# A change to a kernel

A Trainium2 kernel in raw Bass. Each change is traced through the code before it is run; then its result is given, and at the end why.

## The inputs

The reference program's inputs, by name, type and shape:

~~~text
L0_attn_x: float32 [8, 1024, 512]
L0_attn_Wd_q_w: float32 [512, 256]
L0_attn_Wd_q_b: float32 [256]
L0_attn_Wu_q_w: float32 [256, 512]
L0_attn_Wu_q_b: float32 [512]
L0_attn_Wq_r_w: float32 [256, 512]
L0_attn_Wq_r_b: float32 [512]
L0_attn_Wk_r_w: float32 [512, 512]
L0_attn_Wk_r_b: float32 [512]
L0_attn_Wd_kv_w: float32 [512, 256]
L0_attn_Wd_kv_b: float32 [256]
L0_attn_Wu_k_w: float32 [256, 512]
L0_attn_Wu_k_b: float32 [512]
L0_attn_Wu_v_w: float32 [256, 512]
L0_attn_Wu_v_b: float32 [512]
L0_attn_Wo_w: float32 [512, 512]
L0_attn_Wo_b: float32 [512]
L0_ffn_W_r: float32 [512, 512]
L0_ffn_W_k: float32 [512, 512]
L0_ffn_W_v: float32 [512, 512]
L0_ffn_mu_r: float32 [512]
L0_ffn_mu_k: float32 [512]
~~~

## The kernel

This version passes the check below. Parts that the changes do not touch are left out, as marked.

~~~python
import itertools
from contextlib import ExitStack
import concourse.bass as bass
from concourse import mybir
F32 = mybir.dt.float32
F32R = mybir.dt.float32r
ALU = mybir.AluOpType
ACT = mybir.ActivationFunctionType
AX = mybir.AxisListType.X
B, S, D, H = 8, 1024, 512, 16
DL = 256
HD = D // H
P = 128
FC = D // P
LC = DL // P
HG = P // HD
NG = B * FC
CH = 512
TPC = CH // P
CPB = S // CH
# ... lines 21 to 25 left out
def is_first(c):
    return type(c) is int and c == 0
def fold_block(nc, sem, t, w, att, drams, x_v, x_in, x_loaded, ln):
    (wdq_d, wdkv_d, wuq_d, wqr_d, wuk_d, wuv_d, wkr_d, bdq_d, bdkv_d, buq_d, bqr_d, buk_d, bkr_d, buv_d,
     cos_d, sin_d, ident_d) = drams
    with ExitStack() as ctx:
        def sb(name, shape, dt=F32):
            return ctx.enter_context(nc.sbuf_tensor(name, shape, dt))
# ... lines 34 to 69 left out
        stats, mv, rstd, minus_half = (ln[k] for k in ("stats", "mv", "rstd", "minus_half"))
        ln_step, rstd_done, normed, transposed, xhi_done, xlo_done, half_set = (
# ... lines 72 to 240 left out
NQ = S // CH
QT = CH // P
ROWS = 3 * HD
MR = 4
# ... lines 245 to 249 left out
USE = (tiles(0, 0, HALF_TILES) + tiles(1, 0, UNIT_TILES) + [(0, HALF_TILES, 0)]
       + tiles(1, UNIT_TILES, HALF_TILES) + [(1, HALF_TILES, 0)])
USES = len(USE)
STEPS = USES
ROWS_AT = [USE.index((half, HALF_TILES, 0)) for half in range(2)]
BANK = [(sum(j < HALF_TILES for _, j, _ in USE[:u]) + (USE[u][1] == HALF_TILES)) % MR for u in range(USES)]
# ... lines 256 to 261 left out
def slot_buffers(sb, r, margin=0):
# ... lines 263 to 277 left out
            "bo": sb("bo", [P, D]), "gate3": sb("gate3", [P, D])}
# ... lines 279 to 283 left out
def raw_weights2(sb):
    return [sb("early_inverse", [P, B - 1, SC]), sb("raw_skip2", [P, FC * D - (B - 1) * SC])] + [sb(f"raw_{k}", [P, FC, D]) for k in "kr"]
def mix_start(buffers, small, raw, inverse, own, sem):
    return {
        **{k: buffers[k][:] for k in ("o_hi", "o_lo", "x_in", "bo", "gate3", "relu")},
        "o_in": own("o_in", [P, FC, CH]),
        "w_hi": {k: buffers[f"w_{k}_hi"][:] for k in "ok"},
        "w_lo": {k: buffers[f"w_{k}_lo"][:] for k in "okr"},
        "w_raw": {k: a[:] for k, a in zip("okr", raw)},
        "sums": buffers["relu"][:].rearrange("p r t -> p (r t)")[:, 0:(B - 1) * SC].rearrange("p (b c) -> p b c", b=B - 1),
        "inverse": inverse[:],
# ... lines 295 to 301 stand in the diff
        "o_stored": [sem(f"o_stored{q}") for q in range(NQ)],
        "l_stored": [sem(f"l_stored{q}") for q in range(NQ)],
# ... lines 304 to 316 stand in the diff
def load_group(sp, att, scratch, n, r):
    qh_d, ql_d, kh_d, kl_d, v_d = scratch
    for part, src in enumerate((qh_d, ql_d, qh_d)):
        for qc in range(NQ):
            sp.dma_start(att["q"][r][part * HD:(part + 1) * HD, qc, :, :].bitcast(F32),
                         src[n, :, qc * CH:(qc + 1) * CH].rearrange("(a p) t -> p a t", p=HD)).then_inc(att["loaded"][r], 16)
    for part, src in enumerate((kh_d, kh_d, kl_d)):
        sp.dma_start(att["k"][r][part * HD:(part + 1) * HD, :, :].bitcast(F32),
                     src[n].rearrange("(a p) t -> p a t", p=HD)).then_inc(att["loaded"][r], 16)
    sp.dma_start(att["v"][r][:], v_d[n]).then_inc(att["v_loaded"][r], 16)
def max_product(nc, pe, att, banks, ident, m, r, loads, u):
    half, j, kc = USE[u]
    bank = banks[BANK[u]]
    if EARLIER[u] >= 0 or not is_first(m):
        pe.wait_ge(att["m_read"], m * USES + EARLIER[u] + 1)
    if j == HALF_TILES:
        pe.wait_ge(att["m_rows"], m * 2 + half + 1)
        nc.tensor.transpose(bank[0:HALF_TILES, 0:P], att["row_max"][:, half, :], ident[:]).then_inc(att["m_scored"], 1)
        return
    if u == 0:
        pe.wait_ge(att["loaded"][r], 16 * LOADS * loads)
# ... lines 338 to 340 left out
def max_reduce(nc, dve, att, banks, m, u):
    half, j, kc = USE[u]
    bank = banks[BANK[u]]
    part_max, row_max, neg_max = att["part_max"], att["row_max"], att["neg_max"]
    dve.wait_ge(att["m_scored"], m * USES + u + 1)
    if j == HALF_TILES:
        if half == 1 or not is_first(m):
            dve.wait_ge(att["m_stacked"][1 - half], 16 * (m + half))
        nc.vector.tensor_scalar(neg_max[:, :], bank[0:HALF_TILES, 0:P], -1.0, None,
                                ALU.mult).then_inc(att["m_read"], 1)
# ... lines 351 to 360 left out
def project_block(nc, sem, held, t, w, x_v, x_in, x_loaded, ln, att, grouped, scratch):
# ... lines 362 to 366 left out
    RING = 4
# ... lines 368 to 371 left out
    with ExitStack() as ctx:
        def sb(name, shape, dt=F32):
            return ctx.enter_context(nc.sbuf_tensor(name, shape, dt))
# ... lines 375 to 377 left out
        stats, mv, rstd, minus_half = (ln[k] for k in ("stats", "mv", "rstd", "minus_half"))
# ... lines 379 to 387 left out
        rotated_too = ctx.enter_context(nc.psum_tensor("ps_rotated", [P, 2, CH], F32))
        ps_t = [turned[:, i, :] for i in range(TR)]
        ps_r = rotated_too[:, 0, :]
        ps_m = [two[:, i, :] for two in (turned, rotated_too) for i in range(2)]
        ps_p = [ctx.enter_context(nc.psum_tensor(f"ps_p{i}", [P, CH], F32)) for i in range(RING)]
        ln_step, rstd_done, normed, transposed, xhi_done, xlo_done = (
# ... lines 394 to 590 left out
        def _(dve):
            def statistics(c, par, loads):
                dve.wait_ge(x_loaded[par], 16 * loads)
                x = x_in[par]
                for s in range(TPC):
                    v = nc.vector.bn_stats(stats[:, s, :], x[:, s, :])
                v.then_inc(ln_step, 1)
                dve.wait_ge(ln_step, c * 3 + 1)
                dve.sem_inc(held, 1)
                for s in range(TPC):
                    v = nc.vector.bn_aggr(mv[:, s, :], stats[:, s, :])
                v.then_inc(ln_step, 1)
                dve.wait_ge(ln_step, c * 3 + 2)
                nc.vector.tensor_scalar(rstd[:, :], mv[:, :, 1], EPS, None, ALU.add).then_inc(ln_step, 1)
# ... lines 605 to 687 left out
def attend_block(nc, sem, held, t, att, scratch, o_d, l_s, inv_d, slot2, mix, x_v, wo_d, wr_d, wk_d, bo_d, mur_d, muk_d):
    KB = 2
    ROUNDS = KT // KB
    UNITS = NQ * ROUNDS
    UT = KB * HG
    TILES = UNITS * UT
    SR = 3
    PR = 3
# ... lines 696 to 698 left out
    RUN = TILES + NQ
    L_AT = 2 * UT
    HALF_RUN = ROUNDS * UT + 1
    assert RUN % SR == 0 and R3 * UNITS % PR == 0
    def is_last(n):
        return type(n) is int and n == NG - 1
    def place(e):
        return e + (e >= L_AT) + (e >= L_AT + ROUNDS * UT)
    def l_place(n, qc):
        return RUN if is_last(n) and qc == NQ - 1 else L_AT + (qc + 1) * HALF_RUN
    def taken(n, v):
# ... lines 710 to 715 stand in the diff
        l_d = l_s.rearrange("(n a) t -> n a t", a=HG)
        ctx.enter_context(nc.sbuf_tensor("slot1_place", [P, SLOT], F32, side="right"))
        group_views(att, slot2)
        qs, ks, vt, ones = att["q"], att["k"], att["v"], att["ones"]
        loaded, v_loaded, m_scored, m_read, m_stacked = (att[k] for k in ("loaded", "v_loaded", "m_scored", "m_read", "m_stacked"))
        probs = sb("probs", [P, PR, KB, HG, CH])
        pairs = sb("pairs", [P, ROUNDS, HG, CH])
        o_sb = sb("o_sb", [P, NQ, CH])
        l_sb = sb("l_sb", [P, NQ, CH])
# ... lines 725 to 730 stand in the diff
        pv_done = sem("pv_done")
        pair_done = sem("pair_done")
# ... lines 733 to 738 left out
        def rounds(step):
            for n in range(NG):
                step(n // R3, n % R3, n)
        @block.sync
        def _(sp):
            def store_o(n, qc):
                sp.wait_ge(o_out, n * NQ + qc + 1)
                sp.sem_inc(held, 1)
                sp.dma_start(o_d[n, :, qc * CH:(qc + 1) * CH], o_sb[:, qc, :]).then_inc(o_stored[qc], 16)
            def store_l(n, qc):
                sp.wait_ge(exped, taken(n, l_place(n, qc)))
                sp.sem_inc(held, 1)
                sp.dma_start(l_d[n, :, qc * CH:(qc + 1) * CH], l_sb[0:P - HD + 1:HD, qc, :]).then_inc(l_stored[qc], 16)
            def load_weight(k, src):
                sp.dma_start(mix["w_raw"][k], src.rearrange("(c p) n -> p c n", p=P)).then_inc(mix["w_loaded"][k], 16)
# ... lines 754 to 761 left out
            def first_chunk_of_the_mix():
                load_weight("o", wo_d)
# ... lines 764 to 777 stand in the diff
                    load_group(sp, att, scratch, n + 2, (r + 2) % R3)
                elif n + 2 == NG:
                    weights_of_the_mix()
                else:
                    first_chunk_of_the_mix()
# ... lines 783 to 795 stand in the diff
            for r in range(1, R3):
                sp.dma_start(ks[r][ROWS:ROWS + 1, :, :].bitcast(F32),
                             ks[0][ROWS:ROWS + 1, :, :].bitcast(F32)).then_inc(rows_set, 16)
            rounds(step)
            store_o(NG - 1, 1)
            store_l(NG - 1, 1)
        SPREAD = [[1] * UT + [0] for _ in range(UNITS)]
        SPREAD[ROUNDS][UT] = 1
        SPREAD[UNITS - 1][UT] = 1
# ... lines 805 to 810 stand in the diff
                v = place(u * UT + x)
                if u == 0 and x == 0 and type(n) is int and n == 1:
# ... lines 813 to 821 stand in the diff
                if u == 0:
                    pe.wait_ge(v_loaded[r], 16 * (i + 1))
                if w == 0 and not (is_first(n) and qc == 0):
                    pe.wait_ge(o_out, n * NQ + qc)
                pe.wait_ge(exped, taken(n, place(u * UT + UT - 1)))
                for k in range(KB):
                    kt = w * KB + k
                    for a in range(HG):
                        m = nc.tensor.matmul(ps_o[a * HD:(a + 1) * HD, :], vt[r][:, kt, a * HD:(a + 1) * HD],
                                             probs[:, (r * UNITS + u) % PR, k, a, :], start=kt == 0, stop=kt == KT - 1)
# ... lines 832 to 838 stand in the diff
                    elif k == 0:
                        pe.wait_ge(joined, 16 * (n * NQ + qc + 1))
# ... lines 841 to 852 stand in the diff
                        nc.tensor.matmul(l[a * HD:(a + 1) * HD, :], ones[:, :], pairs[:, w, a, :], start=w == 0, stop=False)
                pv(n, i, r, UNITS - 1)
                for k in range(KB):
                    for a in range(HG):
                        m = nc.tensor.matmul(l[a * HD:(a + 1) * HD, :], ones[:, :], probs[:, (r * UNITS + UNITS - 1) % PR, k, a, :],
                                             start=False, stop=k == KB - 1)
                m.then_inc(sum_done, SUMS)
            def step(i, r, n):
                r1 = (r + 1) % R3
                i1 = i + 1 if r1 == 0 else i
                todo = [] if is_last(n) else list(range(STEPS))
# ... lines 864 to 884 left out
        def _(act):
            def take_o(n, qc):
                act.wait_ge(pv_done, n * UNITS + (qc + 1) * ROUNDS)
                if not is_first(n):
                    act.wait_ge(o_stored[qc], 16 * n)
                nc.scalar.copy(o_sb[:, qc, :], ps_o[:, :]).then_inc(o_out, 1)
            def take_l(n, qc):
                v = l_place(n, qc)
# ... lines 893 to 899 stand in the diff
                        take_o(n, 0)
                    if u == ROUNDS + 2:
                        take_l(n, 0)
                    if u == 1 and not is_first(n):
                        take_o(n - 1, 1)
                    if u == 2 and not is_first(n):
                        take_l(n - 1, 1)
                    if u >= PR or not is_first(n):
                        act.wait_ge(pv_done, n * UNITS + u - PR + 1)
                        qc, w = divmod(u - PR, ROUNDS)
# ... lines 910 to 916 stand in the diff
                    take_l(n, 1)
            rounds(step)
        @block.gpsimd
        def _(pool):
            def step(i, r, n):
                if is_last(n):
                    return
                for u in range(UNITS):
                    qc, w = divmod(u, ROUNDS)
                    h = n * NQ + qc
                    if not (is_first(n) and qc == 0):
# ... lines 928 to 935 left out
                    pool.wait_ge(exped, taken(n, place(u * UT + UT - 1)))
                    nc.gpsimd.tensor_tensor(pairs[:, w, :, :], probs[:, (r * UNITS + u) % PR, 0, :, :], probs[:, (r * UNITS + u) % PR, 1, :, :],
                                            ALU.add).then_inc(pair_done, 1)
                    if w == 1:
                        pool.wait_ge(pair_done, h * ADDS + 2)
                        nc.gpsimd.dma_start(pairs[:, 1, :, :], pairs[:, 0, :, :], accum_op=ALU.add).then_inc(joined, 16)
                    if w == 3:
                        pool.wait_ge(pair_done, h * ADDS + 4)
                        nc.gpsimd.tensor_tensor(pairs[:, 3, :, :], pairs[:, 2, :, :], pairs[:, 3, :, :],
                                                ALU.add).then_inc(pair_done, 1)
            rounds(step)
        @block.vector
        def _(dve):
            def step(i, r, n):
                def weight_high(k):
                    dve.wait_ge(mix["w_loaded"][k], 16)
                    nc.vector.tensor_copy(mix["w_hi"][k], mix["w_raw"][k]).then_inc(mix["w_split_hi"], 1)
                def weight_low(k, split):
                    dve.wait_ge(mix["w_split_hi"], split)
                    nc.vector.tensor_tensor(mix["w_lo"][k], mix["w_raw"][k], mix["w_hi"][k], ALU.subtract).then_inc(mix["w_split_lo"], 1)
                def pair(u):
                    qc, w = divmod(u, ROUNDS)
                    h = n * NQ + qc
                    if w == 0 and qc == 0:
                        dve.wait_ge(joined, 16 * h)
                        dve.wait_ge(pair_done, h * ADDS)
                    elif w == 0:
                        dve.wait_ge(joined_last, 1)
                    elif w == 1:
                        dve.wait_ge(sum_done, (h - 1) * SUMS + 1)
                    elif w == 3:
                        dve.wait_ge(sum_done, h * SUMS)
                    dve.wait_ge(exped, taken(n, place(u * UT + UT - 1)))
                    nc.vector.tensor_tensor(pairs[:, w, :, :], probs[:, (r * UNITS + u) % PR, 0, :, :], probs[:, (r * UNITS + u) % PR, 1, :, :],
                                            ALU.add).then_inc(pair_done, 1)
                def pair_onto(w, h, done):
                    dve.wait_ge(pair_done, h * ADDS + w + 1)
                    nc.vector.tensor_tensor(pairs[:, w, :, :], pairs[:, w - 1, :, :], pairs[:, w, :, :], ALU.add).then_inc(done, 1)
# ... lines 974 to 979 left out
                pair(0)
                pair(1)
                pair_onto(1, n * NQ, joined_last)
                pair(2)
                dve.wait_ge(mix["inv_stored"], 16)
                weight_high("o")
                pair(3)
# ... lines 987 to 1001 stand in the diff
def mix_block(nc, sem, held, t, mix, x_v, o_d, l_d, inv_d, wv_d, out_d):
    RELU = 2
    with ExitStack() as ctx:
        def sb(name, shape, dt=F32):
            return ctx.enter_context(nc.sbuf_tensor(name, shape, dt))
        w_hi = {**mix["w_hi"], **{k: sb(f"mix_w_{k}_hi", [P, FC, D], F32R)[:] for k in "rv"}}
        w_lo = {**mix["w_lo"], "v": sb("mix_w_v_lo", [P, FC, D], F32R)[:]}
        bo, mu_r, mu_k, x_in = mix["bo"], mix["mu_r"], mix["mu_k"], mix["x_in"]
        o_in, o_hi, o_lo = mix["o_in"], mix["o_hi"], mix["o_lo"]
        xk_hi = sb("xk_hi", [P, FC, CH], F32R)
        xk_lo = sb("xk_lo", [P, FC, CH], F32R)
        xr_hi = sb("xr_hi", [P, FC, CH], F32R)
        xr_lo = sb("xr_lo", [P, FC, CH], F32R)
        ka_hi = sb("ka_hi", [P, FC, CH], F32R)
        ka_lo = sb("ka_lo", [P, FC, CH], F32R)
        xs = [sb(f"xs{i}", [P, TPC, D]) for i in range(2)]
# ... lines 1018 to 1024 stand in the diff
        xT = [sb(f"xT{i}", [P, FC, CH + 1]) for i in range(2)]
        stats, mv, rstd, minus_half = (mix[k] for k in ("stats", "mv", "rstd", "minus_half"))
        ps_t = [ctx.enter_context(nc.psum_tensor(f"mix_t{i}", [P, CH], F32)) for i in range(FC)]
        ps_p = [ctx.enter_context(nc.psum_tensor(f"mix_p{i}", [P, CH], F32)) for i in range(TPC)]
        w_loaded, small_loaded, w_split_hi, w_split_lo = (mix[k] for k in ("w_loaded", "small_loaded", "w_split_hi", "w_split_lo"))
        l_loaded, inv_done, inv_stored = (mix[k] for k in ("l_loaded", "inv_done", "inv_stored"))
        x_loaded, o_loaded, inv_loaded = (mix[k] for k in ("x_loaded", "o_loaded", "inv_loaded"))
        o_div, oh_done, ol_done = (mix[k] for k in ("o_div", "oh_done", "ol_done"))
        xb_done = sem("xb_done")
        wo_done = sem("wo_done")
        x1_done = sem("x1_done")
        ln_step = sem("mix_ln_step")
# ... lines 1037 to 1052 left out
        xrh_done = sem("xrh_done")
        xrl_done = sem("xrl_done")
# ... lines 1055 to 1061 left out
        v_done = sem("mix_v_done")
        gated = sem("gated")
        out_done = sem("out_done")
# ... lines 1065 to 1073 stand in the diff
            with eng.Fori(1, last_i) as i:
                body(i, False)
# ... lines 1076 to 1089 stand in the diff
            def body(i, last):
                for par in range(CPB):
                    c = i * CPB + par
                    if not last:
                        sp.wait_ge(wo_done, c * TPC + 2 * TPC)
                        sp.sem_inc(held, 1)
# ... lines 1096 to 1101 stand in the diff
                        for s in range(TPC):
                            sp.wait_ge(out_done, c * TPC + s + 1)
# ... lines 1104 to 1112 left out
        def _(pe):
# ... lines 1114 to 1123 left out
            def project(c):
                pe.wait_ge(ol_done, c + 1)
                for s in range(TPC):
                    if type(c) is not int or c >= 2:
                        pe.wait_ge(gated, (c - 2) * TPC + s + 1)
                    by_token(s, o_hi, o_lo, "o").then_inc(wo_done, 1)
            def transposes(c):
                pe.wait_ge(normed, c + 1)
                for f in range(FC):
                    if not is_first(c):
# ... lines 1134 to 1137 left out
            def body(i, last):
                for par in range(CPB):
                    c = i * CPB + par
                    more = not (last and par == CPB - 1)
                    if more:
# ... lines 1143 to 1149 stand in the diff
                        else:
                            pe.wait_ge(gated, (c - 1) * TPC + g + 1)
                        gs = slice(g * P, (g + 1) * P)
# ... lines 1153 to 1166 stand in the diff
            pe.wait_ge(w_split_lo, 1)
            project(0)
# ... lines 1169 to 1171 left out
        def _(act):
            def weights_high(k):
                act.wait_ge(w_loaded[k], 16)
                nc.scalar.copy(w_hi[k], w_raw[k]).then_inc(w_split_hi, 1)
            def o_high(c):
                act.wait_ge(o_div, c + 1)
                if not is_first(c):
                    act.wait_ge(wo_done, c * TPC)
                nc.scalar.copy(o_hi[:], o_in[:]).then_inc(oh_done, 1)
            def x_T(c, par, batch):
                for f in range(FC):
# ... lines 1183 to 1189 left out
                    nc.scalar.copy(xT[par][:, f, 1:CH + 1], ps_t[f][:, :]).then_inc(xT_done, 1)
            def quarter_highs(c, par, seen):
                if not is_first(c):
                    act.wait_ge(k_done, c * FC)
                for f in range(FC):
                    act.wait_ge(*((xk_done, c + 1) if f == FC - 1 else (quarter_mixed, seen + f + 1)))
                    nc.scalar.copy(xk_hi[:, f, :], xT[1 - par][:, f, 1:CH + 1]).then_inc(xkh_done if f == FC - 1 else quarter_hi, 1)
# ... lines 1197 to 1199 left out
                nc.scalar.copy(xr_hi[:], diff[:]).then_inc(xrh_done, 1)
            def highs(c):
# ... lines 1202 to 1204 left out
                nc.scalar.copy(xk_hi[:], mixed[:]).then_inc(xkh_done, 1)
# ... lines 1206 to 1208 left out
                nc.scalar.copy(xr_hi[:], diff[:]).then_inc(xrh_done, 1)
            def body(i, last):
                for par in range(CPB):
                    c = i * CPB + par
                    more = not (last and par == CPB - 1)
                    def square_hi(g):
# ... lines 1215 to 1217 left out
                        nc.scalar.copy(ka_hi[:, g, :], relu[:, g % RELU, :]).then_inc(kah_done, 1)
                    for g in range(FC):
# ... lines 1220 to 1222 left out
                        nc.scalar.activation(relu[:, g % RELU, :], ps_p[g][:, :], ACT.Relu).then_inc(relu_done, 1)
# ... lines 1224 to 1226 left out
                    for s in range(TPC):
                        act.wait_ge(r_done, c * TPC + s + 1)
                        if s == 0 and not is_first(c):
                            act.wait_ge(out_stored, 32 * c)
                        nc.scalar.activation(gate[s], ps_p[s][:, :], ACT.Sigmoid).then_inc(gate_done, 1)
                    if more:
                        x_T(c + 1, 1 - par, i + par)
                        if not (last and par == CPB - 2):
                            o_high(c + 2)
                        if last and par == CPB - 2:
# ... lines 1237 to 1247 stand in the diff
        def _(pool):
            nc.gpsimd.memset(xT[0][:, :, 0:1], 0.0).then_inc(zero_done, 1)
# ... lines 1250 to 1252 left out
            def inv_std(c):
                pool.wait_ge(ln_step, c * 3 + 3)
# ... lines 1255 to 1261 stand in the diff
                nc.gpsimd.tensor_tensor(o_lo[:], o_in[:], o_hi[:], ALU.subtract).then_inc(ol_done, 1)
# ... lines 1263 to 1269 stand in the diff
                    pool.wait_ge(xr_done, c)
                pool.sem_inc(held, 1)
                nc.gpsimd.tensor_copy(xT[1][:, :, 0:1], xT[0][:, :, CH:CH + 1]).then_inc(edge_done, 1)
            def body(i, last):
                for par in range(CPB):
# ... lines 1275 to 1278 left out
                    for g in range(FC):
                        pool.wait_ge(relu_done, c * FC + g + 1)
                        nc.gpsimd.tensor_tensor(relu[:, g % RELU, :], relu[:, g % RELU, :], relu[:, g % RELU, :],
                                                ALU.mult).then_inc(sq_done, 1)
# ... lines 1283 to 1292 left out
                    for s in range(TPC):
                        pool.wait_ge(gated, c * TPC + s + 1)
                        nc.gpsimd.tensor_tensor(gate[s], gate[s], xs[par][:, s, :], ALU.add).then_inc(out_done, 1)
# ... lines 1296 to 1307 stand in the diff
            def weights_low(n):
# ... lines 1309 to 1326 stand in the diff
                    v = nc.vector.bn_aggr(mv[:, s, :], stats[:, s, :])
                v.then_inc(ln_step, 1)
                dve.wait_ge(ln_step, c * 3 + 2)
                nc.vector.tensor_scalar(rstd[:, :], mv[:, :, 1], EPS, None, ALU.add).then_inc(ln_step, 1)
            def normalise(c, par):
                x = xs[par]
                dve.wait_ge(rstd_done, c + 1)
                if not is_first(c):
                    dve.wait_ge(transposed, c * FC)
                for s in range(TPC):
                    v = nc.vector.tensor_scalar(xn[:, s, :], x[:, s, :], mv[:, s, 0:1], rstd[:, s:s + 1],
# ... lines 1338 to 1346 stand in the diff
                if par == 0:
                    dve.wait_ge(zero_done, 1)
# ... lines 1349 to 1351 left out
                nc.vector.tensor_tensor(diff[:], cur, prev, ALU.subtract).then_inc(diff_done, 1)
                dve.wait_ge(diff_done, c + 1)
                for f in range(FC):
                    v = nc.vector.scalar_tensor_tensor(mixed[:, f, :], diff[:, f, :], mu_k[:, f:f + 1], prev[:, f, :],
                                                       ALU.mult, ALU.add)
# ... lines 1357 to 1359 left out
                for f in range(FC):
                    if f in (0, 2):
                        free_bank(1 + f // 2)
                    v = nc.vector.scalar_tensor_tensor(diff[:, f, :], diff[:, f, :], mu_r[:, f:f + 1], prev[:, f, :],
                                                       ALU.mult, ALU.add)
                v.then_inc(xr_done, 1)
                free_bank(3)
            def quarter_shift(c, par, seen, free_bank=lambda s: None):
                mix_k, x, before = xT[1 - par][:, :, 1:CH + 1], xT[par][:, :, 1:CH + 1], xT[par][:, :, 0:CH]
                def low(f):
                    dve.wait_ge(*((xkh_done, c + 1) if f == FC - 1 else (quarter_hi, seen + f + 1)))
                    nc.vector.tensor_tensor(xk_lo[:, f, :], mix_k[:, f, :], xk_hi[:, f, :],
# ... lines 1372 to 1378 stand in the diff
                for f in range(FC):
                    dve.wait_ge(xT_done, c * FC + f + 1)
                    nc.vector.tensor_tensor(diff[:, f, :], x[:, f, :], before[:, f, :],
                                            ALU.subtract).then_inc(diff_done if f == FC - 1 else quarter_diff, 1)
                    dve.wait_ge(*((diff_done, c + 1) if f == FC - 1 else (quarter_diff, seen + f + 1)))
                    nc.vector.scalar_tensor_tensor(mix_k[:, f, :], diff[:, f, :], mu_k[:, f:f + 1], before[:, f, :],
                                                   ALU.mult, ALU.add).then_inc(xk_done if f == FC - 1 else quarter_mixed, 1)
                    if f >= 1:
                        low(f - 1)
                        free_bank(f - 1)
                low(FC - 1)
                for f in range(FC):
                    v = nc.vector.scalar_tensor_tensor(diff[:, f, :], diff[:, f, :], mu_r[:, f:f + 1], before[:, f, :],
                                                       ALU.mult, ALU.add)
                v.then_inc(xr_done, 1)
                free_bank(FC - 1)
# ... lines 1395 to 1415 stand in the diff
                        dve.wait_ge(v_done, c * TPC + s + 1)
# ... lines 1417 to 1445 stand in the diff
    def scratch(name, shape, dt):
        return nc.dram_tensor(name, shape, dt, kind="Internal").ap()
    qk = [scratch(n, (B, FC, P, S), F32) for n in ("q_hi_scratch", "q_lo_scratch", "k_hi_scratch", "k_lo_scratch")]
    v_s = scratch("v_scratch", (B, FC, P, KT, P), F32)
    o_s = scratch("o_scratch", (NG, P, S), F32)
    l_s = scratch("l_scratch", (NG * HG, S), F32)
    inv_s = scratch("inv_scratch", (NG * HG, S), F32)
    x_v = x.rearrange("b (h s p) d -> b h p s d", h=CPB, p=P)
    with ExitStack() as ctx:
        def sem(name):
            return ctx.enter_context(nc.semaphore(name))
        held = sem("held")
        def lasting(name, shape, dt=F32):
            return ctx.enter_context(nc.sbuf_tensor(name, shape, dt))
# ... lines 1460 to 1467 left out
        att = {
# ... lines 1469 to 1474 left out
            "loaded": [sem(f"stack_loaded{r}") for r in range(R3)],
# ... lines 1476 to 1478 left out
            "m_read": sem("m_read"),
# ... lines 1480 to 1485 left out
        with ExitStack() as early:
            def sb(name, shape, dt=F32):
                return early.enter_context(nc.sbuf_tensor(name, shape, dt))
# ... lines 1489 to 1496 left out
            x_in = [early.enter_context(nc.sbuf_tensor(f"x_in{i}", [P, TPC, D], F32, side="right")) for i in range(CPB)]
            early.enter_context(nc.sbuf_tensor("slot1_rest", [P, SLOT - CPB * TPC * D], F32, side="right"))
            x_loaded = [sem(f"x_loaded{i}") for i in range(CPB)]
            ln = {
                "xT_hi": [sb("xT_hi0", [P, FC, CH], F32R)], "xT_lo": [sb("xT_lo0", [P, FC, CH], F32R)],
                "stats": sb("ln_stats", [P, TPC, 6]), "mv": sb("ln_mv", [P, TPC, 2]),
                "rstd": sb("ln_rstd", [P, TPC]), "minus_half": sb("ln_minus_half", [P, TPC]),
                "turned": early.enter_context(nc.psum_tensor("ps_turned", [P, TR, CH], F32)),
                **{k: sem(k) for k in ("ln_step", "rstd_done", "normed", "transposed", "xhi_done", "xlo_done", "half_set")},
# ... lines 1506 to 1511 left out
        mix = mix_start({**mix0, **mix_buffers2(lasting)}, small, raw0[2:] + raw2[2:], raw2[0], lasting, sem)
# ... lines 1513 to 1515 left out
def kernel(**inputs):
# ... lines 1517 to 1519 left out
    def given(name):
# ... lines 1521 to 1552 left out
~~~

## The check

Each version is built for the chip and then run in the instruction-level simulator with its race detector on. The run must end, and the outputs must be finite and agree with the reference within bounds. A version can fail by a data race, a semaphore race, a deadlock, NaN or inf, wrong values, a read of memory that it has not written, or a refusal by the build. The simulator fills memory that was never written with NaN and refuses most reads of bytes that still belong to an earlier tile.

## Change 1, to the kernel above

~~~diff
--- before.py
+++ after.py
@@ -295,7 +295,7 @@
         **small,
         "w_loaded": {k: sem(f"w_loaded_{k}") for k in "okrv"},
         "small_loaded": sem("small_loaded"),
-        "x_loaded": sem("mix_x_loaded"), "o_loaded": sem("o_loaded"), "inv_loaded": sem("inv_loaded"),
+        "x_loaded": sem("mix_x_loaded"), "o_loaded": sem("o_loaded"), "inv_loaded": sem("inv_loaded"), "inv_loaded_1": sem("inv_loaded_1"),
         "o_div": sem("o_div"), "oh_done": sem("oh_done"), "ol_done": sem("ol_done"),
         "w_split_hi": sem("w_split_hi"), "w_split_lo": sem("w_split_lo"),
         "l_loaded": sem("l_loaded"), "inv_done": sem("inv_done"), "inv_stored": sem("inv_stored"),
@@ -304,13 +304,13 @@
     }
 def by_batch(a):
     return a.rearrange("(b h) t -> b (h t)", b=B).rearrange("b (p c) -> p b c", p=P)
-def load_inverse(sp, mix, inv_d, dst, b, par):
+def load_inverse(sp, mix, inv_d, dst, b, par, loaded="inv_loaded"):
     cs = slice(par * CH, (par + 1) * CH)
     inv_v = inv_d.rearrange("(b g a) t -> b g a t", g=FC, a=HG)
     for a in range(HG):
         sp.dma_start(dst[a * HD:(a + 1) * HD, :, :].bitcast(F32),
                      inv_v[b, :, a, cs].rearrange("(o g) t -> o g t", o=1).broadcast_to([HD, FC, CH])
-                     ).then_inc(mix["inv_loaded"], 16)
+                     ).then_inc(mix[loaded], 16)
 def load_heads(sp, mix, o_d, b, par):
     o_v = o_d.rearrange("(b g) p t -> b p g t", g=FC)
     sp.dma_start(mix["o_in"][:], o_v[b, :, :, par * CH:(par + 1) * CH]).then_inc(mix["o_loaded"], 16)
@@ -710,6 +710,10 @@
         if is_first(n):
             return v + (v < L_AT)
         return n * RUN + v
+    def in_last(n, v):
+        if is_last(n):
+            return v
+        return v - RUN if n == NG - 2 and v >= RUN else None
     with ExitStack() as ctx:
         def sb(name, shape, dt=F32):
             return ctx.enter_context(nc.sbuf_tensor(name, shape, dt))
@@ -725,6 +729,11 @@
         ps_s = [ctx.enter_context(nc.psum_tensor(f"ps_s{i}", [P, CH], F32)) for i in range(SR)]
         ps_m = [ctx.enter_context(nc.psum_tensor(f"ps_m{i}", [P, CH], F32)) for i in range(MR)]
         ps_o = ctx.enter_context(nc.psum_tensor("ps_o", [P, CH], F32))
+        wide = ps_s + ps_m
+        WR = SR + MR
+        def bank(n, v):
+            w = in_last(n, v)
+            return ps_s[v % SR] if w is None else wide[w % WR]
         rows_set = sem("rows_set")
         scored = sem("scored")
         exped = sem("exped")
@@ -764,14 +773,17 @@
                 for q in range(NQ):
                     sp.wait_ge(o_stored[q], 16 * FC)
                 load_heads(sp, mix, o_d, 0, 0)
+                sp.wait_ge(mix["inv_stored"], 16)
+                load_inverse(sp, mix, inv_d, mix["o_lo"], 0, 0)
+                load_inverse(sp, mix, inv_d, mix["w_hi"]["k"], 0, 1, "inv_loaded_1")
                 sp.dma_start(mix["bo"], bo_d.rearrange("(a n) -> a n", a=1).broadcast_to([P, D])).then_inc(mix["small_loaded"], 16)
                 sp.dma_start(mix["x_in"], x_v[0, 0]).then_inc(mix["x_loaded"], 16)
             def first_inverse_of_the_mix():
                 sp.wait_ge(mix["inv_done"], 1)
                 sp.dma_start(by_batch(inv_d)[:, 0:B - 1, :], mix["inverse"]).then_inc(mix["inv_stored"], 16)
-                sp.wait_ge(mix["inv_stored"], 16)
-                load_inverse(sp, mix, inv_d, mix["o_lo"], 0, 0)
             def step(i, r, n):
+                if is_last(n):
+                    first_inverse_of_the_mix()
                 if not is_first(n):
                     sp.wait_ge(pv_done, n * UNITS)
                 if n + 2 < NG:
@@ -783,13 +795,14 @@
                 if not is_first(n):
                     store_o(n - 1, 1)
                     store_l(n - 1, 1)
-                if is_last(n):
-                    first_inverse_of_the_mix()
-                else:
+                if not is_last(n):
                     stack_max(sp, held, att, n + 1, (r + 1) % R3, 0)
                 store_o(n, 0)
                 store_l(n, 0)
-                if not is_last(n):
+                if is_last(n):
+                    sp.wait_ge(mix["ol_done"], 1)
+                    load_heads(sp, mix, o_d, 0, 1)
+                else:
                     stack_max(sp, held, att, n + 1, (r + 1) % R3, 1)
             for s in att["v_stored"]:
                 sp.wait_ge(s, 16 * B * CPB)
@@ -805,6 +818,17 @@
         assert sum(map(sum, SPREAD)) == STEPS
         @block.tensor
         def _(pe):
+            def bank_free(n, v):
+                w = in_last(n, v)
+                if w is None:
+                    if v >= SR or not is_first(n):
+                        pe.wait_ge(exped, taken(n, v - SR))
+                elif w < SR:
+                    pe.wait_ge(exped, taken(NG - 1, w - SR))
+                elif w < WR:
+                    pe.wait_ge(m_read, NG * USES)
+                else:
+                    pe.wait_ge(exped, taken(NG - 1, w - WR))
             def scores(n, r, u, x):
                 qc, w = divmod(u, ROUNDS)
                 a, kt = x % HG, w * KB + x // HG
@@ -813,9 +837,8 @@
                     pe.wait_ge(rows_set, 16 * (R3 - 1))
                 if w == 0 and x == 0:
                     pe.wait_ge(m_stacked[qc], 16 * (n + 1))
-                if v >= SR or not is_first(n):
-                    pe.wait_ge(exped, taken(n, v - SR))
-                nc.tensor.matmul(ps_s[v % SR][:, :], ks[r][:, a, kt * P:(kt + 1) * P],
+                bank_free(n, v)
+                nc.tensor.matmul(bank(n, v)[:, :], ks[r][:, a, kt * P:(kt + 1) * P],
                                  qs[r][:, qc, a, :], start=True, stop=True).then_inc(scored, 1)
             def pv(n, i, r, u):
                 qc, w = divmod(u, ROUNDS)
@@ -832,7 +855,7 @@
                 m.then_inc(pv_done, 1)
             def sums(n, qc):
                 v = l_place(n, qc)
-                pe.wait_ge(exped, taken(n, v - SR))
+                bank_free(n, v)
                 for k, w in enumerate(SUMMED):
                     if k == 0 and is_last(n):
                         pe.wait_ge(joined_last, 1)
@@ -841,12 +864,12 @@
                     else:
                         pe.wait_ge(pair_done, (n * NQ + qc + 1) * ADDS)
                     for a in range(HG):
-                        m = nc.tensor.matmul(ps_s[v % SR][a * HD:(a + 1) * HD, :], ones[:, :], pairs[:, w, a, :],
+                        m = nc.tensor.matmul(bank(n, v)[a * HD:(a + 1) * HD, :], ones[:, :], pairs[:, w, a, :],
                                              start=k == 0, stop=k == SUMS - 1)
                     m.then_inc(sum_done, 1)
             def pv_and_sums_at_the_end(n, i, r):
-                l = ps_s[l_place(n, 1) % SR]
-                pe.wait_ge(exped, taken(n, l_place(n, 1) - SR))
+                l = bank(n, l_place(n, 1))
+                bank_free(n, l_place(n, 1))
                 for w in range(ROUNDS - 1):
                     pe.wait_ge(pair_done, (n * NQ + 1) * ADDS + w + 1)
                     for a in range(HG):
@@ -893,7 +916,7 @@
                 act.wait_ge(sum_done, (n * NQ + qc + 1) * SUMS)
                 if not is_first(n):
                     act.wait_ge(l_stored[qc], 16 * n)
-                nc.scalar.copy(l_sb[:, qc, :], ps_s[v % SR][:, :]).then_inc(exped, 1)
+                nc.scalar.copy(l_sb[:, qc, :], bank(n, v)[:, :]).then_inc(exped, 1)
             def step(i, r, n):
                 for u in range(UNITS):
                     if u == ROUNDS + 1:
@@ -910,7 +933,7 @@
                         act.wait_ge(pair_done, (n * NQ + qc) * ADDS + w + 1)
                     for x in range(UT):
                         act.wait_ge(scored, n * TILES + u * UT + x + 1)
-                        nc.scalar.activation(probs[:, (r * UNITS + u) % PR, x // HG, x % HG, :], ps_s[place(u * UT + x) % SR][:, :],
+                        nc.scalar.activation(probs[:, (r * UNITS + u) % PR, x // HG, x % HG, :], bank(n, place(u * UT + x))[:, :],
                                              ACT.Exp, scale=SCALE).then_inc(exped, 1)
                 if is_last(n):
                     take_o(n, 1)
@@ -987,15 +1010,13 @@
                 pair_onto(3, n * NQ, pair_done)
                 weight_low("o", 1)
                 pair(4)
-                weight_high("k")
+                pair(5)
                 dve.wait_ge(mix["o_loaded"], 16)
                 dve.wait_ge(mix["inv_loaded"], 16 * HG)
                 nc.vector.tensor_tensor(mix["o_in"][:], mix["o_in"][:], mix["o_lo"].bitcast(F32), ALU.mult).then_inc(mix["o_div"], 1)
-                pair(5)
-                weight_low("k", 2)
+                pair(6)
                 dve.wait_ge(mix["o_div"], 1)
                 nc.vector.tensor_copy(mix["o_hi"], mix["o_in"][:]).then_inc(mix["oh_done"], 1)
-                pair(6)
                 dve.wait_ge(mix["oh_done"], 1)
                 nc.vector.tensor_tensor(mix["o_lo"], mix["o_in"][:], mix["o_hi"], ALU.subtract).then_inc(mix["ol_done"], 1)
             rounds(step)
@@ -1018,7 +1039,7 @@
         diff = sb("diff", [P, FC, CH])
         mixed = sb("mixed", [P, FC, CH])
         relu = mix["relu"]
-        w_raw = {**mix["w_raw"], "v": diff[:]}
+        w_raw = {**mix["w_raw"], "v": x_in[:]}
         xn = mixed
         gate_most = sb("gate", [P, TPC - 1, D])
         gate = [gate_most[:, s, :] for s in range(TPC - 1)] + [mix["gate3"]]
@@ -1065,9 +1086,9 @@
         out_stored = sem("out_stored")
         block = ctx.enter_context(nc.Block())
         out_v = out_d.rearrange("b (h s p) d -> b h p s d", h=CPB, p=P)
-        ORDER = "okrv"
+        ORDER = "orkv"
         sums, inv = (gate[s][:, 0:SC].rearrange("p (b c) -> p b c", b=1) for s in range(2))
-        first_inverse = ka_hi
+        first_inverse = w_hi["k"]
         last_i = B - 1
         def chunks(eng, body):
             body(0, False)
@@ -1076,14 +1097,12 @@
             body(last_i, True)
         @block.sync
         def _(sp):
-            load_heads(sp, mix, o_d, 0, 1)
-            load_inverse(sp, mix, inv_d, first_inverse, 0, 1)
-            sp.dma_start(diff[:], wv_d.rearrange("(c p) n -> p c n", p=P)).then_inc(w_loaded["v"], 16)
+            sp.dma_start(xs[1][:], x_v[0, 1]).then_inc(x_loaded, 16)
+            sp.wait_ge(xb_done, TPC)
+            sp.dma_start(x_in[:], wv_d.rearrange("(c p) n -> p c n", p=P)).then_inc(w_loaded["v"], 16)
             for stored in mix["l_stored"] + mix["o_stored"]:
                 sp.wait_ge(stored, 16 * NG)
             sp.dma_start(sums, by_batch(l_d)[:, B - 1:B, :]).then_inc(l_loaded, 16)
-            sp.wait_ge(xb_done, TPC)
-            sp.dma_start(x_in[:], x_v[0, 1]).then_inc(x_loaded, 16)
             sp.wait_ge(inv_done, 2)
             sp.dma_start(by_batch(inv_d)[:, B - 1:B, :], inv).then_inc(inv_stored, 16)
             sp.wait_ge(inv_stored, 32)
@@ -1096,6 +1115,8 @@
                         load_heads(sp, mix, o_d, i + 1, par)
                         load_inverse(sp, mix, inv_d, o_lo, i + 1, par)
                         sp.wait_ge(xb_done, c * TPC + 2 * TPC)
+                        if is_first(c):
+                            sp.wait_ge(w_split_lo, len(ORDER))
                         sp.sem_inc(held, 1)
                         sp.dma_start(x_in[:], x_v[i + 1, par]).then_inc(x_loaded, 16)
                     if last and par == CPB - 1:
@@ -1143,7 +1164,7 @@
                         project(c + 1)
                     pe.wait_ge(xkl_done, c + 1)
                     if is_first(c):
-                        pe.wait_ge(w_split_lo, 2)
+                        pe.wait_ge(w_split_lo, 3)
                     for g in range(FC):
                         if more:
                             pe.wait_ge(x1_done, (c + 1) * TPC + g + 1)
@@ -1153,14 +1174,14 @@
                         product(ps_p[g][:, :], lambda f: w_hi["k"][:, f, gs], lambda f: w_lo["k"][:, f, gs],
                                 lambda f: xk_hi[:, f, :], lambda f: xk_lo[:, f, :]).then_inc(k_done, 1)
                     pe.wait_ge(xrl_done, c + 1)
-                    if is_first(c):
-                        pe.wait_ge(w_split_lo, len(ORDER))
                     for s in range(TPC):
                         pe.wait_ge(relu_done, c * TPC + s + 1)
                         by_token(s, xr_hi, xr_lo, "r").then_inc(r_done, 1)
                     if more:
                         transposes(c + 1)
                     pe.wait_ge(kal_done, c * FC + FC)
+                    if is_first(c):
+                        pe.wait_ge(w_split_lo, len(ORDER))
                     for s in range(TPC):
                         pe.wait_ge(gate_done, c * TPC + s + 1)
                         by_token(s, ka_hi, ka_lo, "v").then_inc(v_done, 1)
@@ -1237,11 +1258,13 @@
                             quarter_highs(c + 1, 1 - par, FC - 1)
                         else:
                             highs(c + 1)
-            for k in ORDER[2:]:
-                weights_high(k)
+            weights_high("r")
+            act.wait_ge(o_div, 2)
+            weights_high("k")
             o_high(1)
             x_T(0, 0, 0)
             quarter_highs(0, 0, 0)
+            weights_high("v")
             act.wait_ge(inv_stored, 32)
             chunks(act, body)
         @block.gpsimd
@@ -1255,7 +1278,7 @@
                 nc.gpsimd.tensor_tensor(rstd[:, :], rstd[:, :], minus_half[:, :], ALU.pow).then_inc(rstd_done, 1)
             def divide(c):
                 pool.wait_ge(o_loaded, 16 * (c + 1))
-                pool.wait_ge(inv_loaded, 16 * HG * (c + 1))
+                pool.wait_ge(inv_loaded, 16 * HG * c)
                 nc.gpsimd.tensor_tensor(o_in[:], o_in[:], o_lo[:].bitcast(F32), ALU.mult).then_inc(o_div, 1)
             def o_low(c):
                 pool.wait_ge(oh_done, c + 1)
@@ -1263,7 +1286,8 @@
             def add_bias(c, par, s):
                 if s == 0:
                     pool.wait_ge(x_loaded, 16 * (c + 1))
-                nc.gpsimd.tensor_tensor(xs[par][:, s, :], x_in[:, s, :], bo[:, :], ALU.add).then_inc(xb_done, 1)
+                given = xs[par] if type(c) is int and c == 1 else x_in
+                nc.gpsimd.tensor_tensor(xs[par][:, s, :], given[:, s, :], bo[:, :], ALU.add).then_inc(xb_done, 1)
             def edge(c):
                 pool.wait_ge(xT_done, c * FC + FC)
                 if not is_first(c):
@@ -1296,12 +1320,11 @@
                         if two_more:
                             pool.wait_ge(out_done, c * TPC + s + 1)
                             add_bias(c + 2, par, s)
-            for s in range(TPC):
-                add_bias(0, 0, s)
+            for c in range(CPB):
+                for s in range(TPC):
+                    add_bias(c, c, s)
             inv_std(0)
             edge(0)
-            for s in range(TPC):
-                add_bias(1, 1, s)
             chunks(pool, body)
         @block.vector
         def _(dve):
@@ -1309,18 +1332,17 @@
                 k = ORDER[n]
                 dve.wait_ge(w_split_hi, n + 1)
                 nc.vector.tensor_tensor(w_lo[k], w_raw[k], w_hi[k], ALU.subtract).then_inc(w_split_lo, 1)
-            def residual(c, par):
+            def residual(c, par, s):
                 x = xs[par]
-                for s in range(TPC):
-                    dve.wait_ge(xb_done, c * TPC + s + 1)
-                    dve.wait_ge(wo_done, c * TPC + s + 1)
-                    nc.vector.tensor_tensor(x[:, s, :], ps_p[s][:, :], x[:, s, :], ALU.add).then_inc(x1_done, 1)
-            def statistics(c, par):
-                x = xs[par]
-                for s in range(TPC):
-                    dve.wait_ge(x1_done, c * TPC + s + 1)
-                    v = nc.vector.bn_stats(stats[:, s, :], x[:, s, :])
-                v.then_inc(ln_step, 1)
+                dve.wait_ge(xb_done, c * TPC + s + 1)
+                dve.wait_ge(wo_done, c * TPC + s + 1)
+                nc.vector.tensor_tensor(x[:, s, :], ps_p[s][:, :], x[:, s, :], ALU.add).then_inc(x1_done, 1)
+            def row_stats(c, par, s):
+                dve.wait_ge(x1_done, c * TPC + s + 1)
+                v = nc.vector.bn_stats(stats[:, s, :], xs[par][:, s, :])
+                if s == TPC - 1:
+                    v.then_inc(ln_step, 1)
+            def statistics(c):
                 dve.wait_ge(ln_step, c * 3 + 1)
                 dve.sem_inc(held, 1)
                 for s in range(TPC):
@@ -1338,9 +1360,15 @@
                                                 ALU.subtract, ALU.mult)
                 v.then_inc(normed, 1)
             def norm(c, par):
-                if not (type(c) is int and c == 1):
-                    residual(c, par)
-                statistics(c, par)
+                for s in range(TPC):
+                    if not (type(c) is int and c == 1):
+                        residual(c, par, s)
+                        if s >= 2:
+                            row_stats(c, par, s - 2)
+                shift_low_r(c - 1)
+                for s in range(0 if type(c) is int and c == 1 else TPC - 2, TPC):
+                    row_stats(c, par, s)
+                statistics(c)
                 normalise(c, par)
             def shift(c, par, batch, free_bank=lambda s: None):
                 dve.wait_ge(xT_done, c * FC + FC)
@@ -1372,7 +1400,6 @@
                                             ALU.subtract).then_inc(xkl_done if f == FC - 1 else quarter_lo, 1)
                 if is_first(c):
                     dve.wait_ge(zero_done, 1)
-                    dve.wait_ge(w_split_lo, len(ORDER))
                 else:
                     dve.wait_ge(edge_done, B)
                     dve.wait_ge(xrl_done, c)
@@ -1395,21 +1422,23 @@
             def shift_low_r(c):
                 dve.wait_ge(xrh_done, c + 1)
                 nc.vector.tensor_tensor(xr_lo[:], diff[:], xr_hi[:], ALU.subtract).then_inc(xrl_done, 1)
-            def shift_low(c):
+            def shift_low_k(c):
                 dve.wait_ge(xkh_done, c + 1)
                 nc.vector.tensor_tensor(xk_lo[:], mixed[:], xk_hi[:], ALU.subtract).then_inc(xkl_done, 1)
-                dve.wait_ge(xrh_done, c + 1)
-                nc.vector.tensor_tensor(xr_lo[:], diff[:], xr_hi[:], ALU.subtract).then_inc(xrl_done, 1)
             def body(i, last):
                 for par in range(CPB):
                     c = i * CPB + par
                     more = not (last and par == CPB - 1)
                     def square_lo(g):
                         dve.wait_ge(kah_done, c * FC + g + 1)
+                        if g == 0 and is_first(c):
+                            dve.wait_ge(w_split_lo, len(ORDER))
                         nc.vector.tensor_tensor(ka_lo[:, g, :], relu[:, g % RELU, :], ka_hi[:, g, :],
                                                 ALU.subtract).then_inc(kal_done, 1)
                     if more:
                         norm(c + 1, 1 - par)
+                    else:
+                        shift_low_r(c)
                     for g in range(FC):
                         square_lo(g)
                     def gated_value(s):
@@ -1417,29 +1446,34 @@
                         nc.vector.tensor_tensor(gate[s], ps_p[s][:, :], gate[s], ALU.mult).then_inc(gated, 1)
                     if last and par == CPB - 2:
                         quarter_shift(c + 1, 1 - par, FC - 1, gated_value)
-                        shift_low_r(c + 1)
                     elif more:
                         shift(c + 1, 1 - par, i if par == 0 else i + 1, gated_value)
-                        shift_low(c + 1)
+                        shift_low_k(c + 1)
                     else:
                         for s in range(TPC):
                             gated_value(s)
+            weights_low(1)
+            dve.wait_ge(o_loaded, 32)
+            dve.wait_ge(mix["inv_loaded_1"], 16 * HG)
+            nc.vector.tensor_tensor(o_in[:], o_in[:], first_inverse.bitcast(F32), ALU.mult).then_inc(o_div, 1)
+            residual(0, 0, 0)
+            residual(0, 0, 1)
+            row_stats(0, 0, 0)
             weights_low(2)
-            residual(0, 0)
-            statistics(0, 0)
-            dve.wait_ge(o_loaded, 32)
-            dve.wait_ge(inv_loaded, 32 * HG)
-            nc.vector.tensor_tensor(o_in[:], o_in[:], first_inverse[:].bitcast(F32), ALU.mult).then_inc(o_div, 1)
+            residual(0, 0, 2)
+            row_stats(0, 0, 1)
+            row_stats(0, 0, 2)
+            residual(0, 0, 3)
+            row_stats(0, 0, 3)
+            statistics(0)
             normalise(0, 0)
             dve.wait_ge(oh_done, 2)
             nc.vector.tensor_tensor(o_lo[:], o_in[:], o_hi[:], ALU.subtract).then_inc(ol_done, 1)
-            weights_low(3)
             dve.wait_ge(small_loaded, 16 * 3)
-            quarter_shift(0, 0, 0)
-            residual(1, 1)
+            quarter_shift(0, 0, 0, lambda s: residual(1, 1, s))
             dve.wait_ge(l_loaded, 32)
             nc.vector.reciprocal(inv, sums).then_inc(inv_done, 1)
-            shift_low_r(0)
+            weights_low(3)
             chunks(dve, body)
 def block_program(nc, x, wdqT, bdq, wuq, buq, wqr, bqr, wkr, bkr, wdkvT, bdkv, wuk, buk, wuv, buv, wo, bo,
                   wrT, wkT, wvT, mu_r, mu_k, cos, sin, ident, out):
~~~

### Trace

**Step 1. Hunks in order.**
- `mix_start`: new semaphore `inv_loaded_1`. `load_inverse`: takes the semaphore name.
- `attend_block`: `in_last`, `wide` (ps_s + ps_m, 7 banks), `bank`, `bank_free`.
- `attend_block`, sync: both inverse loads move into `first_chunk_of_the_mix` (`o_lo`, and `w_hi["k"]` on `inv_loaded_1`). `first_inverse_of_the_mix` moves to the head of the last step, and `load_heads(0, 1)` follows `ol_done` 1.
- `attend_block`, tensor and scalar: scores, sums and their readers use `bank`.
- `attend_block`, vector: the k split is dropped; pairs and the division are reordered.
- Mix: `w_raw["v"]` is `x_in`; ORDER is "orkv"; `first_inverse` is `w_hi["k"]`.
- Mix sync: `xs[1]` is loaded at once; wv goes into `x_in`; a new `w_split_lo` wait is added.
- Mix tensor, scalar and pool: weight waits move, `divide` counts `c`, and `add_bias` for chunk 1 works in place.
- Mix vector: `residual`, `row_stats` and `shift_low_r` are split and interleaved.

**Step 2. Slot numbers in `attend_block`.** HD=32, HG=4, UT=8, UNITS=8, TILES=64, RUN=66, L_AT=16, NG=32. For n=31 slot w uses `wide[w % 7]`.
- The sums of n=30, half 1, sit at v = 16 + 2*33 = 82, so w=16 and bank 16%7=2. `take_l` calls `bank(n, v)` with the same pair, so writer and reader agree.
- Slots 0 to 2 wait for `taken(31, w - 3)`, the last users of ps_s[w], since 66%3=0.
- A middle slot 30 waits for slot 23, on the same bank 2.
- The last sums are at slot 66, bank 3, and wait for slot 59, also bank 3.

The mapping is consistent.

**Step 3. Slots 3 to 6 and the max banks.** `pe.wait_ge(m_read, NG * USES)` needs all 66 reads of m=31. Could the tensor queue meet this wait before it has issued those products? `SPREAD[UNITS - 1][UT] = 1` puts the last product at the end of step 30's unit 7. If the scores of group 31 unit 0 are issued inside that unit, slot 3 would wait on products behind it, and the kernel would hang. The issuing loop is left out, so the placement cannot be read. This stays an open risk.

**Step 4. Sync order in `attend_block`.** Does the moved `inv_done` wait block anything the vector engine needs? The inverse covers B-1 batches, groups 0 to 27, stored long before. The vector lines that compute it (974 to 979) are left out, but they precede `pair(0)`. `load_inverse` waits `inv_stored` 16 first, so the DRAM read follows the write. Then `ol_done` 1 comes from the vector engine after `pair(6)`. `o_loaded` 16 and `inv_loaded` 64 come from `first_chunk_of_the_mix`, which is issued earlier in the same step, so no cycle shows.

**Step 5. The two inverses.** Both are issued back to back, each with HG=4 DMAs. The first adds 64 to `inv_loaded`, the second 64 to `inv_loaded_1`. Each wait asks for its own full total. Chunk 2 brings `inv_loaded` to 128, and `divide(2)` waits 16*4*2=128. `w_hi["k"]` is read by the mix multiply, which makes `o_div` 2, and the scalar engine waits `o_div` 2 before `weights_high("k")`. That overwrite is ordered.

**Step 6. Weight counts.** `attend_block` leaves hi=1, lo=1. The scalar engine produces r (2), k (3), v (4). `weights_low(1)`, `(2)`, `(3)` wait for 2, 3, 4, matching "orkv". The tensor engine waits 3 before the k products and 4 before v. `square_lo(0)` waits 4 after `weights_low(3)` on its own queue. All are satisfiable.

**Step 7. `x_in` as raw wv.** Chunk 0 is read from `x_in` by the four adds; sync waits `xb_done` 4, then loads wv. Chunk 2's load into `x_in` waits `w_split_lo` 4, so both splits have read it. The contents are protected.

**Step 8. `x_loaded`, one increment at a time.** `attend_block` issues `sp.dma_start(mix["x_in"], x_v[0, 0]).then_inc(mix["x_loaded"], 16)`. The mix begins with `sp.dma_start(xs[1][:], x_v[0, 1]).then_inc(x_loaded, 16)`. The first consumer is pool's `add_bias(0, 0, 0)`, with `pool.wait_ge(x_loaded, 16 * (c + 1))`, that is 16.

What orders the second DMA behind that wait? The old code had `sp.wait_ge(xb_done, TPC)` before the chunk 1 load, so the wait for 16 had passed before new increments could occur. The new code keeps that wait only for wv, and it stands after the `xs[1]` load.

Does `attend_block`'s sync stream wait for `x_loaded`? After the load its printed waits are `o_out`, `exped` and `ol_done`; none is on `x_loaded`. The end of a block may line up engines, but no printed line there waits on this DMA's own count.

**Step 9. Can queue order close it?** Both DMAs are issued by sync. The Trainium skill's DMA page says completion is not first-in first-out per issuing engine, and that with two DMAs in flight on one semaphore a lower threshold can be met by early increments of the later one. It asks for one semaphore per in-flight slot. If both are in flight together, the count could reach 16 from a mixture of the `x_in` and `xs[1]` increments while part of `x_in` has not landed. The wait for 16 would then be one that different increments can meet. Chunk 1's wait for 32 is the full total and is sound.

**Step 10. Remaining mix order.** `o_loaded` has no such overlap, since the second heads load waits `ol_done` 1. `l_loaded` is awaited at 32, a full total. `norm(1)` skips the residual done in `quarter_shift(0)` and calls `shift_low_r(0)`. `norm(2)` calls `shift_low_r(1)`, and the last body calls `shift_low_r(15)`, so `xrl_done` reaches 16 without a gap. `residual(1, 1, s)` in `free_bank` waits `wo_done` 5 to 8. Its inputs follow `ol_done` 2, issued before `quarter_shift`. In `norm` the row statistics of rows 0 and 1 follow residuals 2 and 3, and rows 2 and 3 follow later, so all four precede `statistics`. In-place addition on `xs[1]` is legal on pool, as both operands are in SBUF.

**Step 11. Weighing.** The suspected fault is the shared `x_loaded`: the wait for 16 in the mix is unordered with the increments of the `xs[1]` load. The possible hang of step 3 would come earlier in time but depends on omitted lines. The data itself is likely to be there in a timed run, so wrong values are less likely than a detector report. The forecast is a semaphore race, with a hang as the second candidate.

Verdict before the run: it fails with a semaphore race (chance of passing: 33 in 100).

### Result

The version failed with a data race.

~~~text
RaceCondition: Single-core race (core 0)
WRITE(xs1) without proper synchronization with prior op READ(l_sb) that updates l_stored0 to 512, but this WRITE only waited on l_stored0 >= 496. Both are SDMA packets (numbered per (queue, engine) ring, over the whole run, in the order their producers registered them): prior is packets on HWDGE queue of SP (qSPDynamicHW) engines 0,1,2,3 (#882 on engine 0); current is packets on HWDGE queue of SP (qSPDynamicHW) engines 0,1,2,3,4,5,6,7,8,9,10,11,12,13,14,15 (#886 on engine 0): the two DMAs spray these bytes over their engines differently (or the simulator does not know which engine moves which  [cut]
Prior Instruction I-4085 :  SP DMACopy out=[dt.float32@l_scratch_set+126976:[[1024, 4], [1, 512]]] in=[dt.float32@l_sb_set:[[32768, 4], [1, 512]]] queue=qSPDynamicHW mode=Copy oob_is_err=True cce_op=AluOpType.bypass single_packet=False ant_dge_precooked=False  update:S[l_stored0]+=16
Current Instruction I-25867 :  SP DMACopy out=[dt.float32@xs1_set:[[2048, 128], [512, 4], [1, 512]]] in=[dt.float32@in_x_set+262144:[[512, 128], [65536, 4], [1, 512]]] queue=qSPDynamicHW mode=Copy oob_is_err=True cce_op=AluOpType.bypass single_packet=False ant_dge_precooked=True  update:S[mix_x_loaded]+=16
~~~

## Trying a fix

The message names a fault that no step of the trace found. The prior packets belong to `store_l(31, 0)`: they read `l_sb` and bring `l_stored0` to 16 * 32 = 512. The current DMA writes `xs1`, which shares bytes with `l_sb`, yet sync had waited only for 496 = 16 * 31. The message is cut after the remark on unlike engine spreads; nothing orders packets across engines. The change put the `xs[1]` load first in the mix, ahead of `sp.wait_ge(stored, 16 * NG)`. Formerly `xs[1]` was first written by pool after `x_loaded` 32, whose load followed those waits. A repair must place the load behind that loop, which covers both `l_stored` and `o_stored`. Putting it also behind `sp.wait_ge(xb_done, TPC)` settles the `x_loaded` doubt of steps 8 and 9, while the wv load stays early.

~~~diff
--- before.py
+++ after.py
@@ -1098,5 +1098,4 @@
         @block.sync
         def _(sp):
-            sp.dma_start(xs[1][:], x_v[0, 1]).then_inc(x_loaded, 16)
             sp.wait_ge(xb_done, TPC)
             sp.dma_start(x_in[:], wv_d.rearrange("(c p) n -> p c n", p=P)).then_inc(w_loaded["v"], 16)
@@ -1104,4 +1103,5 @@
                 sp.wait_ge(stored, 16 * NG)
             sp.dma_start(sums, by_batch(l_d)[:, B - 1:B, :]).then_inc(l_loaded, 16)
+            sp.dma_start(xs[1][:], x_v[0, 1]).then_inc(x_loaded, 16)
             sp.wait_ge(inv_done, 2)
             sp.dma_start(by_batch(inv_d)[:, B - 1:B, :], inv).then_inc(inv_stored, 16)
~~~

All stores out of `l_sb` and `o_sb` have landed before `xs[1]` is written, and `xb_done` 4 shows that the wait for `x_loaded` 16 has passed. Chunk 1 still waits for 32. Chunk 0 needs nothing from the moved load, so no cycle appears, and no buffer or semaphore is added. The remaining risk is a fault later in the mix, where many weight splits and vector operations moved and some code is left out. Chance of passing: 76 in 100.

The patched version passed the check.

The run confirms the repair in the simulator; the patched version was not run on a chip. It cures the fault and gives up loading `xs[1]` at once. "A repair must place the load behind that loop" is too strong: waiting in full for the stores out of the same bytes anywhere ahead of the load, or giving `xs1` other bytes, would serve. The printed wait for 496 is the scalar engine's in `take_l(31, 0)`, and sync has it through `exped`. "Chunk 0 needs nothing from the moved load" is false: pool's `add_bias(1, 1, s)` precedes `inv_std(0)`.

## Why change 1 failed

The rule is the checker's, and the Trainium skill's DMA page supports it: nothing orders DMAs across the 16 engines. Within one ring a later write comes after an earlier read, but the message gives the store engines 0 to 3 and the load all 16, spread differently, so ring order does not cover this pair. From one base (likely), `o_sb` and `l_sb` span 80 to 88 KiB, as does `xs1`. The old `x_in` load, issued behind the stored loop, protected it. A chip could store overwritten sums (not run). For `store_l(31, 0)` several waits of sync lie between, but `store_l(31, 1)`, out of the other half of `l_sb`, is the last DMA of `attend_block`'s printed sync stream, and no printed wait separates it from the `xs[1]` load.

The trace in hindsight. No step asked which `attend_block` buffers lie under `xs1`. Step 8 quoted the moved load and saw that the `xb_done` wait no longer stands ahead of it, but followed only `x_loaded`. It did not name the stored loop, which the diff shows just after the new load, the `xb_done` wait and the wv load, nor add up the shapes of both blocks. Step 10 closed the new access with "legal on pool, as both operands are in SBUF".

The forecast of a semaphore race was not what the check reported. The patch changes both places, so its run does not test `x_loaded` alone.

The lines behind step 3's possible hang are the same in the patched version, and its run ended, so that hang does not occur.

To carry over. When a DMA becomes the first writer of a next-block buffer and moves ahead of a wait on earlier stores, add up both blocks' allocations and check that the stores out of the same bytes are ordered before it, for example awaited in full, or with each byte read and then written on one and the same ring.
